# A change to a kernel

A Trainium2 kernel in Tile for eight cores. Each change is traced through the code before it is run; then its result is given, and at the end why.

## The kernel

This version passes the check below. Parts that the changes do not touch are left out, as marked.

~~~python
import random
import concourse.bass as bass
import concourse.tile as tile
from concourse import mybir
from concourse.masks import make_identity
from concourse.replica_groups import get_cc_xor_peer_info
BF = mybir.dt.bfloat16
F32 = mybir.dt.float32
AF = mybir.ActivationFunctionType
OP = mybir.AluOpType
AX = mybir.AxisListType
ET = mybir.EngineType
ALL = ("core_a", "core_b", "hbm")
NB = 4
# ... lines 15 to 20 stand in the diff
        "L0_xattn_Wq": (ALL, None),
        "L0_xattn_Wk": (ALL, None),
        "L0_xattn_Wv": (ALL, None),
    }
class Bank:
    def __init__(self, name, shape, dtype=F32):
        self.name, self.shape, self.dtype = name, shape, dtype
        self.users, self.t, self.idx = [], None, None
    def __getitem__(self, k):
        return self.t[k]
class Planner:
# ... lines 32 to 34 left out
    def arrive(self, key, t):
        self.ext[key] = t
    def op(self, alts, r=(), w=(), table=None, sets=None, lat=None, bias=0.0, batch=0, urgent=False):
        o = dict(alts=alts, r=list(r), w=list(w), preds=[], succs=[], table=table, sets=sets, lat=lat or {},
                 ready=0.0, bias=bias, batch=batch, urgent=urgent, i=len(self.ops))
        for k in o["r"]:
            if k in self.ext:
                o["ready"] = max(o["ready"], self.ext[k])
            elif k not in self.writers:
                raise KeyError(f"{k} has no writer")
            for p in self.writers.get(k, ()):
                if p not in o["preds"]:
                    o["preds"].append(p)
        for k in o["w"]:
            if isinstance(k, Bank):
                for p in self.writers.get(k, ()):
                    if p not in o["preds"]:
                        o["preds"].append(p)
            self.writers.setdefault(k, []).append(o["i"])
        for k in set(x for x in o["r"] + o["w"] if isinstance(x, Bank)):
            k.users.append(o["i"])
        for p in o["preds"]:
            self.ops[p]["succs"].append(o["i"])
        self.ops.append(o)
        return o
# ... lines 60 to 76 left out
    def plan(self, prio, hold):
# ... lines 78 to 94 left out
        while base:
            fb = sorted(banks[j] for j in range(self.nbanks) if holder[j] is None)
            cand = []
            for i, rd in base.items():
# ... lines 99 to 104 left out
                bt = fb[new - 1] if new else 0.0
                best = None
                for e, (d, fn) in o["alts"].items():
                    st = max(free[e], bt, rd[e])
                    for k in o["banks"]:
                        if k in touch and touch[k][1] != e:
                            st = max(st, touch[k][0] + self.lag(touch[k][1], e))
# ... lines 112 to 153 left out
    def search(self, goal, starts, steps, seed=1):
# ... lines 155 to 165 left out
        for _ in range(starts):
            w, hold = rnd.uniform(0, 8000), rnd.choice([2000, 4000, 8000, 16000])
            attempt([o["path"] + o["bias"] - w * o["batch"] + rnd.uniform(-500, 500) for o in self.ops], hold)
        for _ in range(steps):
# ... lines 170 to 177 left out
    def emit(self, plan, fill):
        order, place, end = plan[0], plan[1], plan[2]
        free = 0.0
        for i, e, st in order:
            o = self.ops[i]
            for k in o["banks"]:
                if k.t is None:
# ... lines 185 to 191 stand in the diff
def kernel(tc, ins, outs):
    nc = tc.nc
    with (
        tc.sbuf_pool(name="const", bufs=1) as cp,
        tc.psum_pool(name="ps", bufs=1) as ps,
    ):
        every = cp.tile([128, 2, 8, 32], BF, name="every")
        recv = [cp.tile([128, 8, 512], BF, name=f"recv{b}") for b in range(NB)]
        with tc.collective(
            replica_groups=[list(range(8))],
            shared_outs=[every[:]] + [r[:] for r in recv],
            sems=1 + NB,
        ) as cc:
            body(tc, nc, ins, outs[0], cp, ps, every, recv, cc)
def body(tc, nc, ins, out, cp, ps, every, recv, cc):
    V, A, P, T, S = nc.vector, nc.scalar, nc.gpsimd, nc.tensor, nc.sync
# ... lines 208 to 210 left out
    def sb(name, shape, dtype=BF):
        return cp.tile(shape, dtype, name=name)
    def rows(ap):
        return ap.rearrange("(p t) d -> p t d", t=2)
    def halves(ap):
        return ap.rearrange("p c (t i) -> p c t i", t=2)
    def flat(ap):
        return ap.rearrange("p a b -> p (a b)")
    def cast(dst, src, r, w, n, bf=False, psum=True, **kw):
        d = 70 + (n * (0.52 if bf else 1.04))
        op({"D": (d, lambda: V.tensor_copy(dst(), src())), "A": (70 + n * 0.8, lambda: A.copy(dst(), src()))}, r, w, **kw)
# ... lines 222 to 224 left out
    ident = sb("ident", [128, 128])
# ... lines 226 to 228 left out
    wl, wvl = sb("wl", [64, 256]), sb("wvl", [32, 256])
    S.dma_start(out=wl[0:32, :], in_=ins["L0_xattn_Wq"][:, :])
    pid = S.partition_id()
    A.dma_start(out=c0[:], in_=rows(ctx[0]))
    A.dma_start(out=x0[:], in_=rows(x[0]))
    A.dma_start(out=wl[32:64, :], in_=ins["L0_xattn_Wk"][:, :])
    P.dma_start(out=wvl[:], in_=ins["L0_xattn_Wv"][:, :])
    cb = [sb(f"cb{g}", [128, 2, 2, 256]) for g in range(2)]
    xb = [sb(f"xb{g}", [128, 2, 2, 256]) for g in range(2)]
    for g in range(2):
        for dst, src in ((cb, ctx), (xb, x)):
            S.dma_start(out=dst[g][:], in_=src[bass.ds(pid * NB + 2 * g, 2), :, :].rearrange("b (p t) d -> p b t d", t=2))
# ... lines 241 to 246 left out
    P.dma_start(out=vrow[0:4, :], in_=ins["L1_xattn_fc1_w"][:, :])
    for i, n in enumerate(early):
        P.dma_start(out=vrow[4 + i:5 + i, :], in_=ins["L1_xattn_" + n][:].unsqueeze(0))
    for i, n in enumerate(late):
        S.dma_start(out=vrow2[i:i + 1, :], in_=ins["L1_xattn_" + n][:].unsqueeze(0))
    S.dma_start(out=fc2n[:], in_=ins["L1_xattn_fc2_w"][:, :].rearrange("(c p) h -> p c h", p=128))
    S.dma_start(out=fb1[:], in_=ins["L1_xattn_fc1_b"][:].unsqueeze(0))
# ... lines 254 to 261 stand in the diff
    V.memset(v0[:], 1.0)
    epst = sb("epst", [128, 1], F32)
    V.memset(epst[:], EPS)
    avg = sb("avg", [128, 128])
    V.memset(avg[:], 1.0 / 256)
    navg = sb("navg", [128, 128])
# ... lines 268 to 277 stand in the diff
    W = sb("W", [128, 8, 15], F32)
    fb1z = sb("fb1z", [128, 4])
    cm = sb("cm", [128, 2, 256])
    LOW = -3000.0
    def center_const():
        P.memset(cm[:], -1.0 / 256)
        for c in range(2):
            P.tensor_tensor(cm[:, c, c * 128:(c + 1) * 128], cm[:, c, c * 128:(c + 1) * 128], ident[:], OP.add)
    G.arrive("pool", 4600)
    op({"P": (1250, center_const)}, ["ident", "pool"], ["cm"], bias=5000)
    def late_memsets():
        P.memset(V2[:], 1.0)
        P.memset(onesf[:], 1.0)
# ... lines 291 to 298 stand in the diff
            for c in range(2):
                for t in range(2):
                    T.transpose(bank[:, c, t, :], s[:, t, c * 128:(c + 1) * 128], ident[:])
        op({"PE": (262, f)}, list(r) + ["ident"], [bank], **kw)
    def mms(dur, f, r, bank, **kw):
        op({"PE": (dur, f)}, r, [bank], **kw)
    c0T, x0T = sb("c0T", [128, 2, 256]), sb("x0T", [128, 2, 256])
    for name, src, dst in (("c0", c0, c0T), ("x0", x0, x0T)):
# ... lines 307 to 355 stand in the diff
        for t in range(2):
            op({"D": (163, lambda dg=dg, m=m, t=t: V.tensor_scalar(dg[:, t, :], ident[:], m[:, t:t + 1], None, OP.mult)),
# ... lines 358 to 370 stand in the diff
        bo = Bank(f"o0{h}", [128, 2, 17])
        def f(bo=bo, p0=p0, h=h):
            for it in range(2):
                for jt in range(2):
                    T.matmul(bo[:, it, :], p0[:, jt, it * 128:(it + 1) * 128], v0[:, jt, h, :], start=jt == 0, stop=jt == 1)
        mms(85, f, [f"p0{h}", "v0"], bo)
        op({"D": (80, lambda bo=bo, h=h: V.reciprocal(rc0[:, :, h], bo[:, :, 16:17]))}, [bo], [f"rc0{h}"])
# ... lines 378 to 387 stand in the diff
            T.transpose(bvr[:, c, 0:7], vrow[:, c * 128:(c + 1) * 128], ident[:7, :7])
    mms(90, f, ["vrow", "ident"], bvr)
    col = sb("col", [128, 2, 7], F32)
    cast(lambda: col[:], lambda: bvr[:, :, 0:7], [bvr], ["col"], 14)
    bvr2 = Bank("tpw2", [128, 2, 8], BF)
    def f():
        for c in range(2):
            T.transpose(bvr2[:, c, 0:6], vrow2[:, c * 128:(c + 1) * 128], ident[:6, :6])
    mms(90, f, ["vrow2", "ident"], bvr2, bias=LOW)
    col2 = sb("col2", [128, 2, 6], F32)
    cast(lambda: col2[:], lambda: bvr2[:, :, 0:6], [bvr2], ["col2"], 12, bias=LOW)
    FC1 = col[:, :, 0:4]
    W1, W2, B2 = [col[:, :, 4 + i:5 + i] for i in range(3)]
    B1, W3, B3, G1, G2, FB2 = [col2[:, :, i:i + 1] for i in range(6)]
    w12 = sb("w12", [128, 2, 1], F32)
    op({"D": (75, lambda: V.scalar_tensor_tensor(w12[:], W1, 1.0 / 16, W2, OP.mult, OP.mult))}, ["col"], ["w12"])
    tw = sb("tw", [128, 2, 256])
    for c in range(2):
        op({"D": (196, lambda c=c: V.tensor_scalar(tw[:, c, :], cm[:, c, :], w12[:, c], None, OP.mult)),
            "A": (358, lambda c=c: A.activation(tw[:, c, :], cm[:, c, :], AF.Copy, scale=w12[:, c]))},
           ["cm", "w12"], ["tw"])
# ... lines 409 to 411 left out
        def f(bM=bM, c=c):
            T.matmul(bM[:], ident[:], tw[:, c, :], start=True, stop=False)
            for k in range(2):
                T.matmul(bM[:], navg[:], tw[:, k, :], start=False, stop=k == 1)
        mms(395, f, ["tw"], bM)
        cast(lambda c=c: M[:, c, :], lambda bM=bM: bM[:], [bM], ["M"], 256)
    r5 = sb("r5", [128, 2, 5])
    def f():
        V.tensor_tensor(r5[:, :, 0:4], FC1, W1.broadcast_to([128, 2, 4]), OP.mult)
        V.scalar_tensor_tensor(r5[:, :, 4:5], B2, 1.0 / 16, W1, OP.mult, OP.mult)
# ... lines 422 to 431 left out
    op({"D": (200, lambda: V.tensor_copy(tb5[:], w5[:, :, 4:5].broadcast_to([128, 2, 128]))),
        "P": (400, lambda: P.tensor_copy(tb5[:], w5[:, :, 4:5].broadcast_to([128, 2, 128])))}, ["w5"], ["tb5"])
    dw2 = sb("dw2", [128, 2, 128])
    for c in range(2):
        op({"P": (574, lambda c=c: P.tensor_scalar(dw2[:, c, :], ident[:], W2[:, c], None, OP.mult)),
            "D": (163, lambda c=c: V.tensor_scalar(dw2[:, c, :], ident[:], W2[:, c], None, OP.mult))},
           ["col"], ["dw2"], bias=LOW)
    LO2 = -4000.0
    b1r = sb("b1r", [128, 2, 128])
    op({"P": (400, lambda: P.tensor_copy(b1r[:], B1.broadcast_to([128, 2, 128])))}, ["col", "col2"], ["b1r"], bias=LO2)
    fc1b = sb("fc1b", [128, 2, 4])
    def f():
        P.tensor_copy(fc1b[:], FC1)
        P.tensor_copy(fb1z[0:1, :], fb1[:])
    op({"P": (280, f)}, ["col", "col2", "ones2", "fb1"], ["fc1b"], bias=LO2)
    bh = Bank("phb", [128, 4])
    def f():
        for c in range(2):
            T.matmul(bh[:], b1r[:, c, :], fc1b[:, c, :], start=c == 0, stop=False)
        T.matmul(bh[:], ones[:], fb1z[:], start=False, stop=True)
# ... lines 452 to 454 left out
    kT, Tb, xT, x1T = [], [], [], []
    for b in range(NB):
        BB, NBT = 0.0, b
        src = cb[b // 2][:, b % 2]
        sk = f"cb{b // 2}"
        st6 = sb(f"st6{b}", [128, 2, 6], F32)
        mv = sb(f"mv{b}", [128, 2, 2], F32)
# ... lines 462 to 472 left out
            op({"D": (163, lambda dr=dr, rs=rs, t=t: V.tensor_scalar(dr[:, t, :], ident[:], rs[:, t:t + 1], None, OP.mult)),
                "P": (574, lambda dr=dr, rs=rs, t=t: P.tensor_scalar(dr[:, t, :], ident[:], rs[:, t:t + 1], None, OP.mult))},
               [f"rs{b}"], [f"dr{b}"], bias=BB, batch=NBT)
        bu = Bank(f"u{b}", [128, 2, 2, 128])
        def f(bu=bu, src=src, dr=dr):
            for c in range(2):
                for t in range(2):
                    T.matmul(bu[:, c, t, :], src[:, t, c * 128:(c + 1) * 128], dr[:, t, :], start=True, stop=True)
        mms(262, f, [sk, f"dr{b}"], bu, bias=BB, batch=NBT)
        uT = sb(f"uT{b}", [128, 2, 256])
        cast(lambda uT=uT: halves(uT[:]), lambda bu=bu: bu[:], [bu], [f"uT{b}"], 512, bias=BB, batch=NBT)
        bk = Bank(f"k{b}", [128, 2, 256])
        def f(bk=bk, uT=uT):
            for c in range(2):
                for k in range(2):
                    T.matmul(bk[:, c, :], M[:, k, c * 128:(c + 1) * 128], uT[:, k, :], start=k == 0, stop=k == 1)
        mms(526, f, ["M", f"uT{b}"], bk, bias=BB, batch=NBT)
        k = sb(f"kT{b}", [128, 2, 256])
        cast(lambda k=k: k[:], lambda bk=bk: bk[:], [bk], [f"kT{b}"], 512, bias=BB, batch=NBT)
        kT.append(k)
        bb = Bank(f"tb{b}", [128, 256])
        def f(bb=bb, uT=uT):
            for c in range(2):
                T.matmul(bb[:], tb5[:, c, :], uT[:, c, :], start=c == 0, stop=c == 1)
        mms(262, f, ["tb5", f"uT{b}"], bb, bias=BB, batch=NBT)
        tb = sb(f"Tb{b}", [128, 256])
        cast(lambda tb=tb: tb[:], lambda bb=bb: bb[:], [bb], [f"Tb{b}"], 256, bias=BB, batch=NBT)
        Tb.append(tb)
        bv1 = Bank(f"v{b}", [128, 2, 4])
        def f(bv1=bv1, uT=uT):
            for t in range(2):
                for c in range(2):
                    T.matmul(bv1[:, t, :], uT[:, c, t * 128:(t + 1) * 128], w5[:, c, 0:4], start=c == 0, stop=c == 1)
        mms(85, f, ["w5", f"uT{b}"], bv1, bias=BB, batch=NBT)
        op({"D": (85, lambda b=b, bv1=bv1: V.tensor_tensor(V1[:, b, :, 0:4], bv1[:], hb[:].unsqueeze(1).broadcast_to([128, 2, 4]), OP.add))},
           [bv1, "hb"], [f"V1{b}"], bias=BB, batch=NBT)
# ... lines 509 to 516 stand in the diff
        P.tensor_copy(FT[:, :, 0:4], fc2n[:])
        P.tensor_copy(FT[:, :, 4:5], FB2)
        P.tensor_copy(FTb[:, :, 0:4], fc2n[:])
        P.tensor_copy(FTb[:, :, 4:5], FB2)
    op({"P": (520, f)}, ["col2", "fc2n"], ["FT"], bias=LO2)
    bf = Bank("pfb", [128, 5])
    def f():
        for c in range(2):
            T.matmul(bf[:], avg[:], FTb[:, c, :], start=c == 0, stop=c == 1)
    mms(40, f, ["FT"], bf, bias=LO2)
    fbs = sb("fbs", [128, 5], F32)
    cast(lambda: fbs[:], lambda: bf[:], [bf], ["fbs"], 5, bias=LO2)
    CM = sb("CM", [128, 2, 11], F32)
    pr = sb("pr", [128, 2, 55], F32)
    def f():
        P.tensor_tensor(CM[:, :, 0:5], FT[:], fbs[:].unsqueeze(1).broadcast_to([128, 2, 5]), OP.subtract)
        P.tensor_tensor(CM[:, :, 5:10], CM[:, :, 0:5], W3.broadcast_to([128, 2, 5]), OP.mult)
        P.tensor_copy(CM[:, :, 10:11], B3)
    op({"P": (450, f)}, ["FT", "fbs", "col2"], ["CM"], bias=LO2)
    def f():
        for c in range(2):
            P.tensor_tensor(
                pr[:, c, 0:25].rearrange("p (k l) -> p k l", k=5),
                CM[:, c, 0:5].unsqueeze(2).broadcast_to([128, 5, 5]),
                CM[:, c, 0:5].unsqueeze(1).broadcast_to([128, 5, 5]), OP.mult)
            P.tensor_tensor(
                pr[:, c, 25:50].rearrange("p (l k) -> p l k", l=5),
                CM[:, c, 5:10].unsqueeze(2).broadcast_to([128, 5, 5]),
                CM[:, c, 5:10].unsqueeze(1).broadcast_to([128, 5, 5]), OP.mult)
        P.tensor_tensor(pr[:, :, 50:55], CM[:, :, 5:10], CM[:, :, 10:11].broadcast_to([128, 2, 5]), OP.mult)
    op({"P": (900, f)}, ["CM"], ["pr"], bias=LO2)
    bsg = Bank("psg", [128, 55])
    def f():
        for c in range(2):
            T.matmul(bsg[:], onesf[:], pr[:, c, :], start=c == 0, stop=c == 1)
    mms(446, f, ["pr", "ones2"], bsg, bias=LO2)
    sig = sb("sig", [128, 55], F32)
    def f():
        V.tensor_scalar(sig[:, 0:25], bsg[:, 25:50], 1.0 / 16, None, OP.mult)
        V.tensor_scalar(sig[:, 25:50], bsg[:, 0:25], 1.0 / 256, None, OP.mult)
        V.tensor_scalar(sig[:, 50:55], bsg[:, 50:55], 1.0 / 16, None, OP.mult)
    op({"D": (330, f)}, [bsg], ["sig"], bias=LO2)
    g12 = sb("g12", [128, 2, 1], F32)
    tq = sb("tq", [128, 2, 6], F32)
    def f():
# ... lines 562 to 580 stand in the diff
        def f(ba=ba, c=c):
            for t in range(2):
                T.transpose(ba[:, t, :], every[:].rearrange("p t r e -> p t (r e)")[:, t, c * 128:(c + 1) * 128], ident[:])
        mms(132, f, ["every", "ident"], ba)
        cast(lambda c=c: aT[:, c, :].rearrange("p (t i) -> p t i", t=2), lambda ba=ba: ba[:], [ba], ["aT"], 256, bf=True)
    std = sb("std", [128, 8], F32)
    rstd = sb("rstd", [128, 8], F32)
    hp = sb("hp", [128, 8, 4], F32)
    af = every[:].rearrange("p t r e -> p (t r e)")
    for g, bl in enumerate(GROUPS):
        n = 2 * len(bl)
        bo = Bank(f"o1{g}", [128, n, 5])
        for b in bl:
            BB, NBT = 0.0, b
            sl = slice(2 * b, 2 * b + 2)
            br = Bank(f"xr{b}", [128, 2, 256])
            def f(br=br, b=b):
                T.matmul(flat(br[:]), ident[:], xb[b // 2][:, b % 2].rearrange("p t d -> p (t d)"), start=True, stop=False)
                T.matmul(flat(br[:]), ident[:], af, start=False, stop=True)
            mms(526, f, ["every", f"xb{b // 2}"], br, bias=BB, batch=NBT)
            st6 = sb(f"su{b}", [128, 2, 6], F32)
            mv = sb(f"mu{b}", [128, 2, 2], F32)
# ... lines 603 to 609 stand in the diff
               table="E", bias=BB, batch=NBT)
            op({"A": (97, lambda lv=lv, sl=sl: A.activation(std[:, sl], lv[:], AF.Exp, scale=0.5))}, [f"lw{b}"], [f"std{b}"],
               table="E", bias=BB, batch=NBT)
            op({"A": (97, lambda lv=lv, sl=sl: A.activation(rstd[:, sl], lv[:], AF.Exp, scale=-0.5))}, [f"lw{b}"], [f"rstd{b}"],
               table="E", bias=BB, batch=NBT)
            dg = sb(f"dg{b}", [128, 2, 128])
            for t in range(2):
                op({"D": (163, lambda dg=dg, b=b, t=t: V.tensor_scalar(dg[:, t, :], ident[:], std[:, 2 * b + t:2 * b + t + 1], None, OP.mult)),
                    "A": (293, lambda dg=dg, b=b, t=t: A.activation(dg[:, t, :], ident[:], AF.Copy, scale=std[:, 2 * b + t:2 * b + t + 1])),
                    "P": (574, lambda dg=dg, b=b, t=t: P.tensor_scalar(dg[:, t, :], ident[:], std[:, 2 * b + t:2 * b + t + 1], None, OP.mult))},
# ... lines 620 to 628 stand in the diff
                    for c in range(2):
                        T.matmul(bS[:, t, :], xt[:, c, t * 128:(t + 1) * 128], kT[b][:, c, :], start=t == 0 and c == 0, stop=False, skip_group_check=True)
            def f2(bS=bS, dg=dg, b=b):
                for t in range(2):
                    T.matmul(bS[:, t, :], dg[:, t, :], Tb[b][:], start=False, stop=True, skip_group_check=True)
            mms(526, f1, [f"x1T{b}", f"kT{b}"], bS, bias=BB, batch=NBT)
            mms(262, f2, [f"dg{b}", f"Tb{b}"], bS, bias=BB, batch=NBT)
# ... lines 636 to 638 left out
            op({"D": (598, lambda m=m, bS=bS: V.tensor_reduce(m[:], bS[:], AX.X, OP.max, negate=True))},
               [bS], [f"mr{b}"], bias=BB, batch=NBT)
            op({"D": (69, lambda m=m, sl=sl: V.tensor_tensor(m[:], m[:], rstd[:, sl], OP.mult))},
               [f"mr{b}", f"rstd{b}"], [f"m{b}"], bias=BB, batch=NBT)
            for t in range(2):
                op({"A": (451, lambda p=p, bS=bS, m=m, b=b, t=t: A.activation(
                    p[:, t, :], bS[:, t, :], AF.Exp, scale=rstd[:, 2 * b + t:2 * b + t + 1], bias=m[:, t:t + 1]))},
                   [bS, f"m{b}"], [f"p{b}{t}", f"p{b}"], table="E", bias=BB, batch=NBT)
                bp = Bank(f"pt{b}{t}", [128, 2, 128], BF)
                def f(bp=bp, p=p, t=t):
                    for c in range(2):
                        T.transpose(bp[:, c, :], p[:, t, c * 128:(c + 1) * 128], ident[:])
                mms(132, f, [f"p{b}{t}"], bp, bias=BB, batch=NBT)
                cast(lambda pT=pT, t=t: halves(pT[:])[:, :, t, :], lambda bp=bp: bp[:], [bp], [f"pT{b}{t}"], 256, bf=True, bias=BB, batch=NBT)
                def f(bo=bo, pT=pT, b=b, t=t, i=2 * (b - bl[0]) + t):
                    for jt in range(2):
                        T.matmul(bo[:, i, :], pT[:, jt, t * 128:(t + 1) * 128], V1[:, b, jt, :], start=jt == 0, stop=jt == 1)
                mms(45, f, [f"pT{b}{t}", f"V1{b}"], bo, bias=BB, batch=NBT)
        rc = sb(f"rc{g}", [128, n, 1], F32)
        gs = slice(2 * bl[0], 2 * bl[0] + n)
        op({"D": (90, lambda bo=bo, rc=rc: V.reciprocal(rc[:], bo[:, :, 4:5]))}, [bo], [f"rc{g}"], batch=bl[0])
        op({"D": (85, lambda bo=bo, rc=rc, n=n, gs=gs: V.tensor_tensor(hp[:, gs, :], bo[:, :, 0:4], rc[:].broadcast_to([128, n, 4]), OP.mult))},
           [bo, f"rc{g}"], [f"hp{g}"], batch=bl[0])
    for g, bl in enumerate(GROUPS):
        n = 2 * len(bl)
        sl = slice(2 * bl[0], 2 * bl[0] + n)
        GB, NBT = 0.0, bl[0]
        def cat(pre, bl=bl):
            return [f"{pre}{b}" for b in bl]
        op({"A": (1283, lambda: A.preload_act_table_set("gelu_and_others"))}, cat("p"), [f"tg{g}"], sets="G", table="E", bias=GB, batch=NBT)
        op({"A": (110, lambda sl=sl: A.activation(W[:, sl, 0:4], hp[:, sl, :], AF.Gelu))}, [f"hp{g}", f"tg{g}", "ones2"], [f"h1{g}"],
           table="G", bias=GB, batch=NBT)
        op({"A": (1283, lambda: A.preload_act_table_set(EXP_SET))}, [f"h1{g}"], [f"te{g}"], sets="E", table="G", bias=GB + 20000, batch=NBT)
# ... lines 672 to 674 left out
        rs3 = sb(f"rs3{g}", [128, n, 1], F32)
        GK = dict(bias=GB, batch=NBT)
        for lo, nm in ((5, "sh"), (0, "qh")):
            op({"D": (70 + 26 * n, lambda t1=t1, lo=lo, sl=sl, n=n: V.tensor_tensor(
                t1[:, :, lo:lo + 5], W[:, sl, 0:5].unsqueeze(2).broadcast_to([128, n, 5, 5]),
                sig[:, 5 * lo:5 * lo + 25].rearrange("p (k l) -> p k l", l=5).unsqueeze(1).broadcast_to([128, n, 5, 5]), OP.mult))},
               [f"h1{g}", "sig"], [f"t{nm}{g}"], **GK)
            op({"D": (70 + 26 * n, lambda t1=t1, lo=lo, sl=sl: V.tensor_reduce(W[:, sl, 5 + lo:10 + lo], t1[:, :, lo:lo + 5], AX.X, OP.add))},
               [f"t{nm}{g}"], [f"{nm}{g}"], **GK)
        op({"D": (90, lambda t2=t2, sl=sl: V.tensor_tensor(t2[:], W[:, sl, 10:15], W[:, sl, 0:5], OP.mult))}, [f"sh{g}", f"h1{g}"], [f"t2{g}"], **GK)
        op({"D": (90, lambda t2=t2, var3=var3: V.tensor_reduce(var3[:, :, 0], t2[:], AX.X, OP.add))}, [f"t2{g}"], [f"va{g}"], **GK)
        op({"D": (71, lambda var3=var3: V.tensor_scalar(var3[:], var3[:], 0.0, EPS, OP.max, OP.add))}, [f"va{g}"], [f"var3{g}"], **GK)
# ... lines 687 to 746 stand in the diff
            bo = Bank(f"o2{b}", [128, 2, 6])
            def f(bo=bo, pT=pT, b=b):
                for it in range(2):
                    for jt in range(2):
                        T.matmul(bo[:, it, :], pT[:, jt, it * 128:(it + 1) * 128], V2[:, b * 2 + jt, :], start=jt == 0, stop=jt == 1)
            mms(85, f, [f"p2{b}", f"V2{g}"], bo, bias=BB, batch=NBT)
            rc = sb(f"rd{b}", [128, 2, 1], F32)
# ... lines 754 to 767 stand in the diff
                bf_ = Bank(f"f{b}{t}", [128, 256])
                def f1(bf_=bf_, b=b, t=t):
                    for c in range(2):
# ... lines 771 to 779 stand in the diff
            ots.append(ot)
    def goal(end):
# ... lines 782 to 788 stand in the diff
        T.matmul(junk[:], warm[:, 0:128], warm[:], start=True, stop=True)
    with tc.manual_schedule(engines={ET.PE, ET.Activation, ET.DVE, ET.Pool}):
        G.emit(best[1], fill)
    for arm in tc.SwitchCoreId(engines=[ET.Pool, ET.SP], n=128):
        rank = arm.logical % 8
        if rank == 0:
# ... lines 795 to 802 stand in the diff
                    in_=recv[b][:, 1:8, :])
        else:
            peer = get_cc_xor_peer_info(arm.logical, rank, node_id_4=arm.node_id_4)
            for b in range(NB):
                cc.remote_dma(
                    recv[b][:, rank, :], ots[b][:].rearrange("p t d -> p (t d)"),
                    remote_sem=cc.sems[1 + b], pid=peer.peer_pid, routing_id=peer.peer_routing_id,
                    dma_engine_mask=peer.peer_dma_mask)
~~~

## The check

Each version is built for the chip and then run in the instruction-level simulator with its race detector on. The run must end, and the outputs must be finite and agree with the reference within bounds. A version can fail by a data race, a semaphore race, a deadlock, NaN or inf, wrong values, a read of memory that it has not written, or a refusal by the build. The simulator fills memory that was never written with NaN and refuses most reads of bytes that still belong to an earlier tile. Tile gives a tile its slot at its first write; tiles of one tag take their slots in the order in which the code first writes them, while other ready work may be reordered; a deadlock over slots is found when the kernel is built.

## Change 1, to the kernel above

~~~diff
--- before.py
+++ after.py
@@ -15,6 +15,7 @@
 EPS = 1e-5
 COLD = 5300.0
 GROUPS = [[0, 1], [2, 3]]
+DIRECT = [0]
 EXP_SET = "natural_log_exp_and_others"
 def input_shard_spec():
     return {
@@ -185,7 +186,7 @@
                     k.t = self.pool.tile(k.shape, k.dtype, name=k.name, tag=f"b{place[k]}")
             if e == "PE":
                 gap = st - free - (700 if free == 0.0 else 100 if st > COLD else 60)
-                for _ in range(int(max(0.0, gap) / 213 + 0.4) if st < COLD else int(max(0.0, gap) * 0.75 / 131)):
+                for _ in range(int(max(0.0, gap) / 213 + 0.4) if st < COLD else int(max(0.0, gap) * 0.9 / 131)):
                     fill()
                 free = end[i]
             o["alts"][e][1]()
@@ -254,8 +255,9 @@
     for k, t in dict(ident=2650, c0=2800, x0=3200, wl=3500, wv=4500, cb0=4700, xb0=5500, cb1=6300, xb1=7100, vrow=6600, vrow2=9500,
                      fc2n=9500, fb1=9500).items():
         G.arrive(k, t)
-    wT = sb("wT", [128, 2, 3, 128])
+    wT = sb("wT", [128, 2, 4, 32])
     V.memset(wT[:], 0.0)
+    wvT = sb("wvT", [128, 2, 32])
     ones = sb("ones", [128, 128])
     V.memset(ones[:], 1.0)
     v0 = sb("v0", [128, 2, 2, 17])
@@ -268,10 +270,10 @@
     V.memset(navg[:], -1.0 / 256)
     V1 = sb("V1", [128, NB, 2, 5])
     V.memset(V1[:], 1.0)
-    Z = sb("Z", [128, 8, 128])
+    Z = sb("Z", [128, NB, 4, 32])
     V.memset(Z[:], 0.0)
-    Baug = sb("Baug", [128, 8, 2, 128])
-    QT = sb("QT", [128, 2, 128])
+    Bg = [sb(f"Bg{g}", [128, 2, 2, len(bl), 32]) for g, bl in enumerate(GROUPS)]
+    QT = sb("QT", [128, 2, 2, 128])
     V.memset(QT[:], 0.0)
     V2 = sb("V2", [128, 8, 6])
     onesf = sb("onesf", [128, 128], F32)
@@ -291,8 +293,8 @@
         P.memset(W[:], 1.0)
         P.memset(fb1z[:], 0.0)
     op({"P": (450, late_memsets)}, ["ident", "pool"], ["ones2"], bias=LOW)
-    for b in range(NB):
-        op({"P": (450, lambda b=b: P.memset(Baug[:, 2 * b:2 * b + 2], 0.0))}, ["ident", "pool"], [f"Baug0{b}"], bias=LOW)
+    for g in range(len(GROUPS)):
+        op({"P": (250, lambda g=g: P.memset(Bg[g][:], 0.0))}, ["ident", "pool"], [f"Bg0{g}"], bias=LOW)
     def tr4(bank, src, r, **kw):
         def f():
             s = src()
@@ -307,49 +309,44 @@
         bk = Bank("tp" + name, [128, 2, 2, 128], BF)
         tr4(bk, lambda src=src: src, [name])
         cast(lambda dst=dst: halves(dst[:]), lambda bk=bk: bk[:], [bk], [name + "T"], 512, bf=True)
-    for key, src, n, s0 in (("wqk", wl, 64, 0), ("wv", wvl, 32, 2)):
+    for key, src, n in (("wqk", wl, 64), ("wv", wvl, 32)):
         bw = Bank("tp" + key, [128, 2, n], BF)
         def f(bw=bw, src=src, n=n):
             for c in range(2):
                 T.transpose(bw[:, c, :], src[:, c * 128:(c + 1) * 128], ident[:n, :n])
         op({"PE": (120, f)}, ["wl" if key == "wqk" else "wv", "ident"], [bw])
-        cast(lambda s0=s0, n=n: wT[:, :, s0:s0 + n // 32, 0:32], lambda bw=bw: bw[:].rearrange("p c (s e) -> p c s e", e=32),
-             [bw], [key + "T"], 2 * n, bf=True)
-    mask = sb("mask", [128, 2], F32)
-    for h in range(2):
-        op({"D": (80, lambda h=h: V.tensor_reduce(mask[:, h:h + 1], ident[:, 16 * h:16 * h + 16], AX.X, OP.add))}, ["ident"], ["mask"])
-    q0 = sb("q0", [128, 256])
-    k0 = [sb(f"k0{h}", [128, 256]) for h in range(2)]
-    for key, slot, dst, src, sk in (("q0", 0, q0, x0T, "x0T"), ("k00", 1, k0[0], c0T, "c0T"), ("k01", 1, k0[1], c0T, "c0T")):
-        bk = Bank("p" + key, [128, 256])
+        if key == "wqk":
+            cast(lambda: wT[:, :, :, 0:16], lambda bw=bw: bw[:].rearrange("p c (s e) -> p c s e", e=16), [bw], ["wqkT"], 128, bf=True)
+        else:
+            cast(lambda: wvT[:], lambda bw=bw: bw[:], [bw], ["wvT"], 64, bf=True)
+    q0, k0 = sb("q0", [64, 256]), sb("k0", [64, 256])
+    for key, slot, dst, src, sk in (("q0", 0, q0, x0T, "x0T"), ("k0", 2, k0, c0T, "c0T")):
+        bk = Bank("p" + key, [64, 256])
         def f(bk=bk, slot=slot, src=src):
             for c in range(2):
-                T.matmul(bk[:], wT[:, c, slot, :], src[:, c, :], start=c == 0, stop=c == 1)
+                T.matmul(bk[:], wT[:, c, slot:slot + 2, :].rearrange("p s e -> p (s e)"), src[:, c, :], start=c == 0, stop=c == 1)
         op({"PE": (262, f)}, [sk, "wqkT"], [bk])
         if key == "q0":
             op({"D": (331, lambda bk=bk: V.tensor_scalar(q0[:], bk[:], 0.25, None, OP.mult)),
                 "A": (264, lambda bk=bk: A.activation(q0[:], bk[:], AF.Copy, scale=0.25))}, [bk], ["q0"])
         else:
-            h = int(key[2])
-            op({"D": (392, lambda bk=bk, dst=dst, h=h: V.tensor_scalar(dst[:], bk[:], mask[:, h:h + 1], None, OP.mult)),
-                "A": (358, lambda bk=bk, dst=dst, h=h: A.activation(dst[:], bk[:], AF.Copy, scale=mask[:, h:h + 1]))},
-               [bk, "mask"], [key])
+            cast(lambda: k0[:], lambda bk=bk: bk[:], [bk], ["k0"], 256)
     bv = Bank("pv0", [128, 2, 32])
     def f():
         for t in range(2):
             for c in range(2):
-                T.matmul(bv[:, t, :], c0T[:, c, t * 128:(t + 1) * 128], wT[:, c, 2, 0:32], start=c == 0, stop=c == 1)
+                T.matmul(bv[:, t, :], c0T[:, c, t * 128:(t + 1) * 128], wvT[:, c, :], start=c == 0, stop=c == 1)
     mms(90, f, ["c0T", "wvT"], bv)
     cast(lambda: v0[:, :, :, 0:16], lambda: bv[:].rearrange("p t (h e) -> p t h e", h=2), [bv], ["v0"], 64)
     mine = sb("mine", [128, 2, 2, 16])
     rc0 = sb("rc0", [128, 2, 2, 1], F32)
     for h in range(2):
-        kk = f"k0{h}"
+        hh = slice(32 * h, 32 * h + 16)
         bs = Bank(f"s0{h}", [128, 2, 256])
-        def f(bs=bs, h=h):
-            for t in range(2):
-                T.matmul(bs[:, t, :], q0[:, t * 128:(t + 1) * 128], k0[h][:], start=True, stop=True)
-        mms(262, f, ["q0", kk], bs)
+        def f(bs=bs, hh=hh):
+            for t in range(2):
+                T.matmul(bs[:, t, :], q0[hh, t * 128:(t + 1) * 128], k0[hh, :], start=True, stop=True)
+        mms(262, f, ["q0", "k0"], bs)
         m = sb(f"m0{h}", [128, 2], F32)
         op({"D": (598, lambda bs=bs, m=m: V.tensor_reduce(m[:], bs[:], AX.X, OP.max, negate=True))}, [bs], [f"m0{h}"])
         dg = sb(f"dg0{h}", [128, 2, 128])
@@ -358,13 +355,13 @@
                 "A": (293, lambda dg=dg, m=m, t=t: A.activation(dg[:, t, :], ident[:], AF.Copy, scale=m[:, t:t + 1])),
                 }, [f"m0{h}"], [f"dg0{h}"])
         bt = Bank(f"st0{h}", [128, 2, 256])
-        def f1(bt=bt, h=h):
-            for t in range(2):
-                T.matmul(bt[:, t, :], k0[h][:, t * 128:(t + 1) * 128], q0[:], start=t == 0, stop=False, skip_group_check=True)
+        def f1(bt=bt, hh=hh):
+            for t in range(2):
+                T.matmul(bt[:, t, :], k0[hh, t * 128:(t + 1) * 128], q0[hh, :], start=t == 0, stop=False, skip_group_check=True)
         def f2(bt=bt, dg=dg):
             for t in range(2):
                 T.matmul(bt[:, t, :], ones[:], flat(dg[:]), start=False, stop=True, skip_group_check=True)
-        mms(262, f1, ["q0", kk], bt)
+        mms(262, f1, ["q0", "k0"], bt)
         mms(262, f2, [f"dg0{h}"], bt)
         p0 = sb(f"p0{h}", [128, 2, 256])
         op({"A": (478, lambda p0=p0, bt=bt: A.activation(p0[:], bt[:], AF.Exp))}, [bt], [f"p0{h}"], table="E")
@@ -378,10 +375,20 @@
         op({"D": (100, lambda bo=bo, h=h: V.tensor_tensor(mine[:, :, h], bo[:, :, 0:16], rc0[:, :, h].broadcast_to([128, 2, 16]), OP.mult))},
            [bo, f"rc0{h}"], [f"mine{h}"])
     def send():
-        inc = cc.remote_dma_broadcast_einops(
-            every[:], mine[:].rearrange("p t h e -> p t (h e)"), remote_sem=cc.sems[0], repeat="R p t e -> S p t R e")
-        cc.wait_inc(cc.sems[0], inc, acquire=[every[:]])
-    op({"P": (100, send)}, ["mine0", "mine1"], ["every"], lat={"*": 4200}, urgent=True)
+        src = mine[:].rearrange("p t h e -> p t (h e)")
+        for arm in tc.SwitchCoreId(engines=[ET.Pool], n=128):
+            rank = arm.logical % 8
+            total = 0
+            for x in (4, 5, 6, 7, 1, 2, 3):
+                peer = get_cc_xor_peer_info(arm.logical, x, node_id_4=arm.node_id_4)
+                cc.remote_dma(
+                    every[:, :, rank, :], src, remote_sem=cc.sems[0], pid=peer.peer_pid, routing_id=peer.peer_routing_id,
+                    dma_engine_mask=peer.peer_dma_mask)
+                back = get_cc_xor_peer_info(arm.logical - rank + (rank ^ x), x, node_id_4=arm.node_id_4)
+                total += bin(back.peer_dma_mask).count("1")
+            P.tensor_copy(every[:, :, rank, :], src)
+            cc.wait_inc(cc.sems[0], total, acquire=[every[:]])
+    op({"P": (100, send)}, ["mine0", "mine1"], ["every"], lat={"*": 3300}, urgent=True)
     bvr = Bank("tpv", [128, 2, 8], BF)
     def f():
         for c in range(2):
@@ -509,8 +516,11 @@
         bx = Bank(f"x{b}", [128, 2, 2, 128], BF)
         tr4(bx, lambda b=b: xb[b // 2][:, b % 2], [f"xb{b // 2}"], batch=b)
         xt = sb(f"xT{b}", [128, 2, 256])
-        cast(lambda xt=xt: halves(xt[:]), lambda bx=bx: bx[:], [bx], [f"xT{b}"], 512, bf=True, bias=BB, batch=NBT)
-        xT.append(xt)
+        if b in DIRECT:
+            xT.append(bx)
+        else:
+            cast(lambda xt=xt: halves(xt[:]), lambda bx=bx: bx[:], [bx], [f"xT{b}"], 512, bf=True, bias=BB, batch=NBT)
+            xT.append(xt)
     FT = sb("FT", [128, 2, 5], F32)
     FTb = sb("FTb", [128, 2, 5])
     def f():
@@ -562,19 +572,21 @@
         P.tensor_tensor(g12[:], G1, G2, OP.mult)
         P.tensor_tensor(tq[:, :, 0:5], FT[:], G2.broadcast_to([128, 2, 5]), OP.mult)
         P.tensor_tensor(tq[:, :, 5:6], B3, g12[:], OP.mult)
-        P.tensor_copy(QT[:, :, 0:4], tq[:, :, 0:4])
+        P.tensor_copy(QT[:, 0, :, 0:4], tq[:, :, 0:4])
         P.tensor_tensor(tq[:, :, 5:6], tq[:, :, 5:6], B2, OP.add)
-        P.tensor_tensor(QT[:, :, 4:5], tq[:, :, 5:6], tq[:, :, 4:5], OP.add)
-        P.tensor_tensor(QT[:, :, 5:10], CM[:, :, 5:10], g12[:].broadcast_to([128, 2, 5]), OP.mult)
-        P.tensor_copy(QT[:, :, 10:11], W2)
-    op({"P": (1200, f)}, ["FT", "CM", "col", "col2"], ["QT"], bias=LO2)
-    bq = Bank("pqt", [128, 2, 128], BF)
-    def f():
-        for c in range(2):
-            T.transpose(bq[:, c, :], QT[:, c, :], ident[:])
-    mms(90, f, ["QT"], bq, bias=LO2)
-    QR = sb("QR", [128, 256])
-    cast(lambda: QR[:], lambda: flat(bq[:]), [bq], ["QR"], 256, bf=True, bias=LO2)
+        P.tensor_tensor(QT[:, 0, :, 4:5], tq[:, :, 5:6], tq[:, :, 4:5], OP.add)
+        P.tensor_tensor(QT[:, 0, :, 5:10], CM[:, :, 5:10], g12[:].broadcast_to([128, 2, 5]), OP.mult)
+        P.tensor_copy(QT[:, 0, :, 10:11], W2)
+        P.tensor_copy(QT[:, 1, :, 32:43], QT[:, 0, :, 0:11])
+    op({"P": (1400, f)}, ["FT", "CM", "col", "col2"], ["QT"], bias=LO2)
+    bq = Bank("pqt", [128, 2, 2, 128], BF)
+    def f():
+        for t in range(2):
+            for c in range(2):
+                T.transpose(bq[:, t, c, :], QT[:, t, c, :], ident[:])
+    mms(262, f, ["QT"], bq, bias=LO2)
+    QR = sb("QR", [128, 2, 256])
+    cast(lambda: halves(QR[:]), lambda: bq[:], [bq], ["QR"], 512, bf=True, bias=LO2)
     aT = sb("aT", [128, 2, 256])
     for c in range(2):
         ba = Bank(f"ta{c}", [128, 2, 128], BF)
@@ -603,7 +615,7 @@
             for t in range(2):
                 op({"D": (340, lambda st6=st6, br=br, t=t: V.bn_stats(st6[:, t, :], br[:, t, :]))}, [br], [f"su{b}{t}"], bias=BB, batch=NBT)
                 op({"D": (75, lambda st6=st6, mv=mv, t=t: V.bn_aggr(mv[:, t, :], st6[:, t, :]))}, [f"su{b}{t}"], [f"mu{b}"], bias=BB, batch=NBT)
-            op({"P": (180, lambda mv=mv, sl=sl: P.tensor_scalar(Z[:, sl, 10:11], mv[:, :, 0:1], -1.0, None, OP.mult))},
+            op({"P": (180, lambda mv=mv, b=b: P.tensor_scalar(Z[:, b, 0:2, 10:11], mv[:, :, 0:1], -1.0, None, OP.mult))},
                [f"mu{b}"], [f"Z10{b}"], bias=BB + LOW, batch=NBT)
             lv = sb(f"lw{b}", [128, 2], F32)
             op({"A": (188, lambda lv=lv, mv=mv: A.activation(lv[:], mv[:, :, 1], AF.Ln, bias=epst[:]))}, [f"mu{b}"], [f"lw{b}"],
@@ -620,9 +632,13 @@
                    [f"std{b}"], [f"dg{b}"], bias=BB, batch=NBT)
             xt = sb(f"x1T{b}", [128, 2, 256])
             x1T.append(xt)
-            op({"D": (335, lambda xt=xt, b=b: V.tensor_tensor(xt[:], xT[b][:], aT[:], OP.add)),
-                "P": (1107, lambda xt=xt, b=b: P.tensor_tensor(xt[:], xT[b][:], aT[:], OP.add))},
-               [f"xT{b}", "aT"], [f"x1T{b}"], bias=BB, batch=NBT)
+            if b in DIRECT:
+                op({"D": (335, lambda xt=xt, b=b: V.tensor_tensor(halves(xt[:]), xT[b][:], halves(aT[:]), OP.add))},
+                   [xT[b], "aT"], [f"x1T{b}"], bias=BB, batch=NBT)
+            else:
+                op({"D": (335, lambda xt=xt, b=b: V.tensor_tensor(xt[:], xT[b][:], aT[:], OP.add)),
+                    "P": (1107, lambda xt=xt, b=b: P.tensor_tensor(xt[:], xT[b][:], aT[:], OP.add))},
+                   [f"xT{b}", "aT"], [f"x1T{b}"], bias=BB, batch=NBT)
             bS = Bank(f"s{b}", [128, 2, 256])
             def f1(bS=bS, xt=xt, b=b):
                 for t in range(2):
@@ -687,60 +703,68 @@
         op({"A": (97, lambda var3=var3, rs3=rs3: A.activation(rs3[:], var3[:], AF.Ln))}, [f"var3{g}"], [f"ln3{g}"], table="E", **GK)
         op({"A": (97, lambda rs3=rs3: A.activation(rs3[:], rs3[:], AF.Exp, scale=-0.5))}, [f"ln3{g}"], [f"rs3{g}"], table="E", **GK)
         aq = sb(f"aq{g}", [128, n, 10], F32)
-        def f(sl=sl, n=n, rs3=rs3, aq=aq):
-            V.tensor_tensor(aq[:], W[:, sl, 0:10], rs3[:].broadcast_to([128, n, 10]), OP.mult)
-        op({"D": (110, f)}, [f"rs3{g}", f"qh{g}"], [f"a1{g}"], bias=GB, batch=NBT)
-        def two(t, i):
+        q1 = sb(f"q1{g}", [128, n, 5], F32)
+        def two(i, bg=Bg[g]):
             u = 5 if i else 10
-            return t[:, :, i, 0:2 * u].rearrange("p n (u k) -> p n u k", u=2)[:, :, :, 0:5]
-        bg = Baug[:, sl]
-        op({x: (d, lambda e=e, bg=bg, aq=aq, n=n: e.tensor_copy(two(bg, 0), aq[:, :, 0:5].unsqueeze(2).broadcast_to([128, n, 2, 5])))
-            for x, e, d in (("D", V, 90), ("P", P, 156))}, [f"a1{g}"] + cat("Baug0"), [f"Bah{g}"], **GK)
-        op({x: (d, lambda e=e, bg=bg, aq=aq: e.tensor_tensor(bg[:, :, 0, 5:10], aq[:, :, 0:5], bg[:, :, 0, 0:5], OP.subtract))
+            return bg[:, i, :, :, 0:2 * u].rearrange("p t b (u k) -> p b t u k", u=2)[:, :, :, :, 0:5]
+        def dup(ap, n=n):
+            return spl(ap).unsqueeze(3).broadcast_to([128, n // 2, 2, 2, 5])
+        def spl(ap):
+            return ap.rearrange("p (b t) k -> p b t k", t=2)
+        def col5(i, k, bg=Bg[g]):
+            return bg[:, i, :, :, k:k + 5].rearrange("p t b k -> p b t k")
+        op({"D": (110, lambda sl=sl, n=n, rs3=rs3, aq=aq: V.tensor_tensor(aq[:], W[:, sl, 0:10], rs3[:].broadcast_to([128, n, 10]), OP.mult))},
+           [f"rs3{g}", f"qh{g}"], [f"a1{g}"], **GK)
+        sq = sig[:, 50:55].unsqueeze(1).broadcast_to([128, n, 5])
+        op({"D": (112, lambda two=two, dup=dup, aq=aq, sq=sq: V.tensor_tensor(two(1), dup(aq[:, :, 5:10]), dup(sq), OP.add))},
+           [f"a1{g}", f"Bg0{g}"], [f"Bqh{g}"], **GK)
+        op({x: (d, lambda e=e, aq=aq, q1=q1, sq=sq: e.tensor_tensor(q1[:], aq[:, :, 5:10], sq, OP.add)) for x, e, d in (("D", V, 90), ("P", P, 178))},
+           [f"a1{g}"], [f"q1{g}"], **GK)
+        op({"D": (90, lambda q1=q1, col5=col5, spl=spl: V.tensor_tensor(col5(1, 10), spl(q1[:]), col5(1, 0), OP.subtract))},
+           [f"q1{g}", f"Bqh{g}"], [f"Bq{g}"], **GK)
+        op({x: (d, lambda e=e, two=two, dup=dup, aq=aq: e.tensor_copy(two(0), dup(aq[:, :, 0:5]))) for x, e, d in (("D", V, 90), ("P", P, 156))},
+           [f"a1{g}", f"Bg0{g}"], [f"Bah{g}"], **GK)
+        op({x: (d, lambda e=e, col5=col5, spl=spl, aq=aq: e.tensor_tensor(col5(0, 5), spl(aq[:, :, 0:5]), col5(0, 0), OP.subtract))
             for x, e, d in (("D", V, 90), ("P", P, 178))}, [f"Bah{g}"], [f"Ba{g}"], **GK)
-        op({"D": (90, lambda aq=aq, n=n: V.tensor_tensor(aq[:, :, 5:10], aq[:, :, 5:10], sig[:, 50:55].unsqueeze(1).broadcast_to([128, n, 5]), OP.add))},
-           [f"a1{g}"], [f"q1{g}"], **GK)
-        op({"D": (90, lambda bg=bg, aq=aq, n=n: V.tensor_copy(two(bg, 1), aq[:, :, 5:10].unsqueeze(2).broadcast_to([128, n, 2, 5])))},
-           [f"q1{g}"] + cat("Baug0"), [f"Bqh{g}"], **GK)
-        op({"D": (90, lambda bg=bg, aq=aq: V.tensor_tensor(bg[:, :, 1, 10:15], aq[:, :, 5:10], bg[:, :, 1, 0:5], OP.subtract))},
-           [f"Bqh{g}"], [f"Bq{g}"], **GK)
         op({"P": (160, lambda sl=sl, aq=aq: P.tensor_copy(V2[:, sl, 0:5], aq[:, :, 0:5]))}, [f"a1{g}", "ones2"], [f"V2{g}"], bias=GB + LOW, batch=NBT)
-        op({"P": (180, lambda sl=sl, n=n: P.tensor_tensor(Z[:, sl, 0:5], W[:, sl, 0:5], std[:, sl].unsqueeze(2).broadcast_to([128, n, 5]), OP.mult))},
+        op({"P": (180, lambda sl=sl, bl=bl: P.tensor_tensor(
+            Z[:, bl[0]:bl[-1] + 1, 0:2, 0:5], W[:, sl, 0:5].rearrange("p (b t) k -> p b t k", t=2),
+            std[:, sl].rearrange("p (b t) -> p b t", t=2).unsqueeze(3).broadcast_to([128, len(bl), 2, 5]), OP.mult))},
            [f"h1{g}"] + cat("std"), [f"Z0{g}"], bias=GB + LOW, batch=NBT)
     ots = []
     for g, bl in enumerate(GROUPS):
+        ab = sb(f"abT{g}", [32 * len(bl), 2, 256])
+        for i in range(2):
+            bt = Bank(f"ab{g}{i}", [32 * len(bl), 2, 128], BF)
+            def f(bt=bt, bg=Bg[g], i=i):
+                for t in range(2):
+                    T.transpose(bt[:, t, :], bg[:, i, t].rearrange("p b x -> p (b x)"), ident[:])
+            mms(132, f, [f"Ba{g}" if i == 0 else f"Bq{g}"], bt, batch=bl[0])
+            cast(lambda ab=ab, i=i: ab[:, i, :].rearrange("p (t i) -> p t i", t=2), lambda bt=bt: bt[:], [bt], [f"ab{g}"], 256,
+                 bf=True, batch=bl[0])
         for b in bl:
             BB, NBT = 0.0, b
-            ab = sb(f"abT{b}", [128, 2, 256])
-            for i in range(2):
-                bt = Bank(f"ab{b}{i}", [128, 2, 128], BF)
-                def f(bt=bt, b=b, i=i):
-                    for t in range(2):
-                        T.transpose(bt[:, t, :], Baug[:, b * 2 + t, i, :], ident[:])
-                mms(132, f, [f"Ba{g}" if i == 0 else f"Bq{g}"], bt, bias=BB, batch=NBT)
-                cast(lambda ab=ab, i=i: ab[:, i, :].rearrange("p (t i) -> p t i", t=2), lambda bt=bt: bt[:], [bt], [f"ab{b}"], 256,
-                     bf=True, bias=BB, batch=NBT)
+            kr = slice(32 * (b - bl[0]), 32 * (b - bl[0]) + 15)
             bs = Bank(f"s2{b}", [128, 2, 256])
-            def f(bs=bs, ab=ab):
+            def f(bs=bs, ab=ab, kr=kr):
                 for t in range(2):
-                    T.matmul(bs[:, t, :], ab[:, 1, t * 128:(t + 1) * 128], ab[:, 0, :], start=True, stop=True)
-            mms(262, f, [f"ab{b}"], bs, bias=BB, batch=NBT)
+                    T.matmul(bs[:, t, :], ab[kr, 1, t * 128:(t + 1) * 128], ab[kr, 0, :], start=True, stop=True)
+            mms(262, f, [f"ab{g}"], bs, bias=BB, batch=NBT)
             m = sb(f"m2{b}", [128, 2], F32)
             dg = sb(f"dh{b}", [128, 2, 128])
-            for t in range(2):
-                op({"D": (336, lambda m=m, bs=bs, t=t: V.tensor_reduce(m[:, t:t + 1], bs[:, t, :], AX.X, OP.max, negate=True))},
-                   [bs], [f"m2{b}{t}"], bias=BB, batch=NBT)
+            op({"D": (598, lambda m=m, bs=bs: V.tensor_reduce(m[:], bs[:], AX.X, OP.max, negate=True))}, [bs], [f"m2{b}"], bias=BB, batch=NBT)
+            for t in range(2):
                 op({"D": (163, lambda dg=dg, m=m, t=t: V.tensor_scalar(dg[:, t, :], ident[:], m[:, t:t + 1], None, OP.mult)),
                     "A": (293, lambda dg=dg, m=m, t=t: A.activation(dg[:, t, :], ident[:], AF.Copy, scale=m[:, t:t + 1]))},
-                   [f"m2{b}{t}"], [f"dh{b}"], bias=BB, batch=NBT)
+                   [f"m2{b}"], [f"dh{b}"], bias=BB, batch=NBT)
             bst = Bank(f"st2{b}", [128, 2, 256])
-            def f1(bst=bst, ab=ab):
+            def f1(bst=bst, ab=ab, kr=kr):
                 for t in range(2):
-                    T.matmul(bst[:, t, :], ab[:, 0, t * 128:(t + 1) * 128], ab[:, 1, :], start=t == 0, stop=False, skip_group_check=True)
+                    T.matmul(bst[:, t, :], ab[kr, 0, t * 128:(t + 1) * 128], ab[kr, 1, :], start=t == 0, stop=False, skip_group_check=True)
             def f2(bst=bst, dg=dg):
                 for t in range(2):
                     T.matmul(bst[:, t, :], ones[:], flat(dg[:]), start=False, stop=True, skip_group_check=True)
-            mms(262, f1, [f"ab{b}"], bst, bias=BB - 300, batch=NBT)
+            mms(262, f1, [f"ab{g}"], bst, bias=BB - 300, batch=NBT)
             mms(262, f2, [f"dh{b}"], bst, bias=BB, batch=NBT)
             pT = sb(f"p2{b}", [128, 2, 256])
             op({"A": (478, lambda pT=pT, bst=bst: A.activation(pT[:], bst[:], AF.Exp))}, [bst], [f"p2{b}"], table="E", bias=BB, batch=NBT)
@@ -754,14 +778,13 @@
             op({"D": (77, lambda bo=bo, rc=rc: V.reciprocal(rc[:], bo[:, :, 5:6]))}, [bo], [f"rd{b}"], bias=BB, batch=NBT)
             op({"D": (71, lambda rc=rc, b=b: V.tensor_tensor(rc[:], rc[:], std[:, 2 * b:2 * b + 2].unsqueeze(2), OP.mult))},
                [f"rd{b}", f"std{b}"], [f"re{b}"], bias=BB, batch=NBT)
-            op({"D": (79, lambda bo=bo, rc=rc, b=b: V.tensor_tensor(Z[:, 2 * b:2 * b + 2, 5:10], bo[:, :, 0:5], rc[:].broadcast_to([128, 2, 5]), OP.mult))},
+            op({"D": (79, lambda bo=bo, rc=rc, b=b: V.tensor_tensor(Z[:, b, 0:2, 5:10], bo[:, :, 0:5], rc[:].broadcast_to([128, 2, 5]), OP.mult))},
                [bo, f"re{b}"], [f"Z5{b}"], bias=BB, batch=NBT)
-            zT = sb(f"zT{b}", [128, 2, 128])
-            for t in range(2):
-                bz = Bank(f"z{b}{t}", [128, 128], BF)
-                op({"PE": (66, lambda bz=bz, i=2 * b + t: T.transpose(bz[:], Z[:, i, :], ident[:]))},
-                   [f"Z5{b}", f"Z0{g}", f"Z10{b}"], [bz], bias=BB, batch=NBT)
-                cast(lambda zT=zT, t=t: zT[:, t, :], lambda bz=bz: bz[:], [bz], [f"zT{b}{t}"], 128, bf=True, bias=BB, batch=NBT)
+            zT = sb(f"zT{b}", [128, 128])
+            bz = Bank(f"z{b}", [128, 128], BF)
+            op({"PE": (66, lambda bz=bz, b=b: T.transpose(bz[:], Z[:, b].rearrange("p q x -> p (q x)"), ident[:]))},
+               [f"Z5{b}", f"Z0{g}", f"Z10{b}"], [bz], bias=BB, batch=NBT)
+            cast(lambda zT=zT: zT[:], lambda bz=bz: bz[:], [bz], [f"zT{b}"], 128, bf=True, bias=BB, batch=NBT)
             ot = sb(f"ot{b}", [128, 2, 256])
             for t in range(2):
                 i = 2 * b + t
@@ -771,9 +794,9 @@
                         T.matmul(bf_[:, c * 128:(c + 1) * 128], x1T[b][:, c, t * 128:(t + 1) * 128], dw2[:, c, :],
                                  start=c == 0, stop=False, skip_group_check=True)
                 def f2(bf_=bf_, zT=zT, t=t):
-                    T.matmul(bf_[:], zT[:, t, :], QR[:], start=False, stop=True, skip_group_check=True)
+                    T.matmul(bf_[:], zT[:], QR[:, t, :], start=False, stop=True, skip_group_check=True)
                 mms(131, f1, [f"x1T{b}", "dw2", f"p2{b}"], bf_, bias=BB - 600, batch=NBT)
-                mms(131, f2, [f"zT{b}{t}", "QR"], bf_, bias=BB, batch=NBT)
+                mms(131, f2, [f"zT{b}", "QR"], bf_, bias=BB, batch=NBT)
                 op({"A": (358, lambda ot=ot, bf_=bf_, t=t, i=i: A.activation(ot[:, t, :], bf_[:], AF.Copy, scale=rstd[:, i:i + 1])),
                     "D": (392, lambda ot=ot, bf_=bf_, t=t, i=i: V.tensor_scalar(ot[:, t, :], bf_[:], rstd[:, i:i + 1], None, OP.mult))},
                    [bf_, f"rstd{b}"], [f"ot{b}"], bias=BB, batch=NBT)
@@ -782,7 +805,7 @@
         t = 0.0
         for b in range(NB):
             done = max(end[i] for i in G.writers[f"ot{b}"])
-            t = max(done + 4300.0, t) + 2950.0
+            t = max(done + 4300.0, t) + 2750.0
         return t
     best = G.search(goal, 60, 800)
     def fill():
@@ -795,8 +818,10 @@
             total = sum(
                 bin(get_cc_xor_peer_info(arm.logical + r, r, node_id_4=arm.node_id_4).peer_dma_mask).count("1")
                 for r in range(1, 8))
+            own = [[0, 1], [2], [3], []]
             for b in range(NB):
-                S.dma_start(out=rows(out[b]), in_=ots[b][:])
+                for o in own[b]:
+                    S.dma_start(out=rows(out[o]), in_=ots[o][:])
                 cc.wait_inc(cc.sems[1 + b], total, acquire=[recv[b][:]])
                 S.dma_start(
                     out=out[:, :, :].rearrange("(r b) (p t) d -> b p r (t d)", b=NB, t=2)[b][:, 1:8, :],
~~~

### Trace

1. The main hunks, in order.
- `DIRECT = [0]` is added, and the PE filler factor goes from 0.75 to 0.9.
- `wT` becomes [128,2,4,32], and `wvT` [128,2,32] is new.
- `Z` becomes [128,4,4,32], `Baug` becomes two `Bg[g]` of [128,2,2,2,32], and `QT` becomes [128,2,2,128].
- The `Bg` memsets move to one per group.
- The layer-0 head masks go; heads sit at partitions 0:16 and 32:48 of `q0` and `k0`.
- `send` becomes seven `cc.remote_dma` calls plus a local copy.
- `xT[0]` stays in PSUM.
- `QT`/`QR` gain a t axis.
- The `Bg` build, the layer-1 transposes, `s2`/`st2`, `Z`/`zT` and the final matmul are re-indexed.
- Rank 0 reorders its own stores.

2. Weights. `bw` for `wqk` is [128,2,64]; split with e=16 it gives s=4, matching `wT[:, :, :, 0:16]`. Slots 0 and 1 are the q heads, slots 2 and 3 the k heads. `V.memset(wT[:], 0.0)` fills columns 16:32. `wT[:, c, slot:slot+2, :]` is 64 columns, so `bk` [64,256] fits and its rows 16:32 are zero. `wvT` gets all 32 columns from its cast, so it needs no memset, and the key "wvT" that `pv0` reads is written by that cast.

3. Layer-0 scores. For h=0 `hh` is 0:16, for h=1 it is 32:48. Both operands start at the same partition, a legal multiple of 32, and K is 16. In `st0`, f1 opens the bank with `start=t == 0` and M=128, which clears the bits of all four quadrants. Its t=1 matmul finds clear bits and overwrites; f2 adds.
Could f1 for h=1 and f2 collide as different row tiles? The Trainium skill's PSUM page reports that error for different row tiles of one tiling mode. f2 has K=128 and so spans every row, which is not a second tile of f1's small mode. The case of mixed modes is not spelled out there, so a small doubt stays.

4. `send`. For rank 3, x=4: the peer is rank 7, and the slot written there is `every[:, :, 3, :]`. `back` is computed for core `arm.logical - 3 + 7`, which is the sender whose mask drives this core's increment. The sum over the seven x values counts one popcount per sender, as the closing block does for rank 0 with its r values. `P.tensor_copy(every[:, :, rank, :], src)` fills the remaining slot, so all eight slots are written before `wait_inc` acquires the tile. `mine` is not rewritten afterwards. The count closes on `total += bin(back.peer_dma_mask).count("1")`.

5. `DIRECT`. `xT[0]` is the Bank itself. The add lists `[xT[b], "aT"]` as reads, so `k.users` holds the bank until then. It offers only "D", which is right since GpSimd cannot read PSUM. `V.tensor_tensor(halves(xt[:]), xT[b][:], halves(aT[:]), OP.add)` has one PSUM input and free dims 2,2,128, three in all. Axes are p,c,t,i on every operand.

6. `QT` and `Z`. Rows 0:11 serve t=0 through `QT[:, 0]`, rows 32:43 serve t=1 through `QT[:, 1, :, 32:43]`; the rest is zero. `bq[:, t, c, :]` goes to `QR[:, t, c*128+i]`. `Z[:, b]` flattens to 128 columns with t at 32t, so `zT` rows 0:11 and 32:43 meet the right rows of `QR[:, t, :]`, and the other t's rows meet zeros. `V.memset(Z[:], 0.0)` covers blocks 2 and 3.

7. `Bg` values. With i=0, `two` covers columns 0:5 and 10:15, and `col5(0, 5)` covers 5:10 with the residue. With i=1, `two` covers 0:5 and 5:10, and `col5(1, 10)` the residue of `q1`. The product over 15 rows is hi·hi + lo·hi + hi·lo, as before. `kr` is 0:15 or 32:47, the same start on both operands. The transposed source `bg[:, i, t]` is [128,64], giving `bt[:, t, :]` of [64,128]. Values and rows agree.

8. Are the `Bg` operands legal for their instructions? The deciding line is `V.tensor_tensor(two(1), dup(aq[:, :, 5:10]), dup(sq), OP.add)`. The output is [128, b=2, t=2, u=2, k=5]. In `Bg[g]` the strides are t 64, b 32, u 5, k 1. The first input has strides b 20, t 10, u 0, k 1. The second has b 0, t 0, u 0, k 1.
So there are four free dims besides the partition. Can they fold to three? In the output b(32) outside t(64) does not fold. Swapping to t,b folds the output to four steps of 32, but the input's 10 and 20 then do not fold. u,k folds in the output to ten, but the input's u step is 0. No joint fold exists for all three operands.

9. What tensor_tensor can carry. The Trainium skill's page on DVE scalar operands names its layout `s3s3d3_tt`, three 3-D patterns. Whether the three include the partition is settled by the running code: `W[:, sl, 0:5].unsqueeze(2).broadcast_to([128, n, 5, 5])`, with free dims n=4,5,5, is a tensor_tensor input of three free dims. So three free dims is the form, and the SBUF page says the partitions come from a separate channel count. The new add has four, with no joint fold. The neighbouring `e.tensor_copy(two(0), dup(...))` also has four, but it is a one-source copy, and a 4-D layout is the general form the SBUF page names. The old code had `two` with n,u,k only, three dims, and only in tensor_copy. This fault does not depend on any schedule. The remaining uncertainty is whether the builder splits such an instruction; nothing printed shows that.

10. Other new tensor_tensor operands: `col5` is b,t,k, three; `q1` is n,k; Pool's `Z` write is b,t,k, three. All fit.

11. Stores. `own = [[0,1],[2],[3],[]]` writes each of outputs 0 to 3 once, and these lie apart from the `1:8` blocks. The wait for `ots[1]` before `cc.sems[1]` depends on no remote arrival but those on `cc.sems[0]`. The planner lines are left out, so the placement with one longer-held bank cannot be checked.

12. Weighing. Indices, values, semaphore counts and stores agree. The one operand that does not fit is the fused `Bqh` add with four unfoldable free dims in an instruction of 3-D patterns, met at build. Mixed row tiles in one bank rank well behind. The forecast is a refusal by the build, with some room for a builder that accepts the pattern.

Verdict before the run: the build refuses it (chance of passing: 39 in 100).

### Result

The version was refused by the build.

~~~text
AssertionError: expected contiguous dims after the partition dim: ap=[[512, 128], [256, 2], [1, 32]]
~~~

## Why change 1 failed

Another version passed the same check. Against the failing version:

~~~diff
--- before.py
+++ after.py
@@ -196,7 +196,7 @@
         tc.sbuf_pool(name="const", bufs=1) as cp,
         tc.psum_pool(name="ps", bufs=1) as ps,
     ):
-        every = cp.tile([128, 2, 8, 32], BF, name="every")
+        every = cp.tile([128, 8, 32, 2], BF, name="every")
         recv = [cp.tile([128, 8, 512], BF, name=f"recv{b}") for b in range(NB)]
         with tc.collective(
             replica_groups=[list(range(8))],
@@ -338,7 +338,7 @@
                 T.matmul(bv[:, t, :], c0T[:, c, t * 128:(t + 1) * 128], wvT[:, c, :], start=c == 0, stop=c == 1)
     mms(90, f, ["c0T", "wvT"], bv)
     cast(lambda: v0[:, :, :, 0:16], lambda: bv[:].rearrange("p t (h e) -> p t h e", h=2), [bv], ["v0"], 64)
-    mine = sb("mine", [128, 2, 2, 16])
+    mine = sb("mine", [128, 2, 16, 2])
     rc0 = sb("rc0", [128, 2, 2, 1], F32)
     for h in range(2):
         hh = slice(32 * h, 32 * h + 16)
@@ -372,21 +372,21 @@
                     T.matmul(bo[:, it, :], p0[:, jt, it * 128:(it + 1) * 128], v0[:, jt, h, :], start=jt == 0, stop=jt == 1)
         mms(85, f, [f"p0{h}", "v0"], bo)
         op({"D": (80, lambda bo=bo, h=h: V.reciprocal(rc0[:, :, h], bo[:, :, 16:17]))}, [bo], [f"rc0{h}"])
-        op({"D": (100, lambda bo=bo, h=h: V.tensor_tensor(mine[:, :, h], bo[:, :, 0:16], rc0[:, :, h].broadcast_to([128, 2, 16]), OP.mult))},
+        op({"D": (100, lambda bo=bo, h=h: V.tensor_tensor(mine[:, h].rearrange("p e t -> p t e"), bo[:, :, 0:16], rc0[:, :, h].broadcast_to([128, 2, 16]), OP.mult))},
            [bo, f"rc0{h}"], [f"mine{h}"])
     def send():
-        src = mine[:].rearrange("p t h e -> p t (h e)")
+        src = mine[:].rearrange("p h e t -> p (h e) t")
         for arm in tc.SwitchCoreId(engines=[ET.Pool], n=128):
             rank = arm.logical % 8
             total = 0
             for x in (4, 5, 6, 7, 1, 2, 3):
                 peer = get_cc_xor_peer_info(arm.logical, x, node_id_4=arm.node_id_4)
                 cc.remote_dma(
-                    every[:, :, rank, :], src, remote_sem=cc.sems[0], pid=peer.peer_pid, routing_id=peer.peer_routing_id,
+                    every[:, rank], src, remote_sem=cc.sems[0], pid=peer.peer_pid, routing_id=peer.peer_routing_id,
                     dma_engine_mask=peer.peer_dma_mask)
                 back = get_cc_xor_peer_info(arm.logical - rank + (rank ^ x), x, node_id_4=arm.node_id_4)
                 total += bin(back.peer_dma_mask).count("1")
-            P.tensor_copy(every[:, :, rank, :], src)
+            P.tensor_copy(every[:, rank], src)
             cc.wait_inc(cc.sems[0], total, acquire=[every[:]])
     op({"P": (100, send)}, ["mine0", "mine1"], ["every"], lat={"*": 3300}, urgent=True)
     bvr = Bank("tpv", [128, 2, 8], BF)
@@ -592,13 +592,13 @@
         ba = Bank(f"ta{c}", [128, 2, 128], BF)
         def f(ba=ba, c=c):
             for t in range(2):
-                T.transpose(ba[:, t, :], every[:].rearrange("p t r e -> p t (r e)")[:, t, c * 128:(c + 1) * 128], ident[:])
+                T.transpose(ba[:, t, :], every[:].rearrange("p r e t -> p (r e) t")[:, c * 128:(c + 1) * 128, t], ident[:])
         mms(132, f, ["every", "ident"], ba)
         cast(lambda c=c: aT[:, c, :].rearrange("p (t i) -> p t i", t=2), lambda ba=ba: ba[:], [ba], ["aT"], 256, bf=True)
     std = sb("std", [128, 8], F32)
     rstd = sb("rstd", [128, 8], F32)
     hp = sb("hp", [128, 8, 4], F32)
-    af = every[:].rearrange("p t r e -> p (t r e)")
+    af = every[:].rearrange("p r e t -> p t (r e)")
     for g, bl in enumerate(GROUPS):
         n = 2 * len(bl)
         bo = Bank(f"o1{g}", [128, n, 5])
@@ -608,7 +608,7 @@
             br = Bank(f"xr{b}", [128, 2, 256])
             def f(br=br, b=b):
                 T.matmul(flat(br[:]), ident[:], xb[b // 2][:, b % 2].rearrange("p t d -> p (t d)"), start=True, stop=False)
-                T.matmul(flat(br[:]), ident[:], af, start=False, stop=True)
+                T.matmul(br[:], ident[:], af, start=False, stop=True)
             mms(526, f, ["every", f"xb{b // 2}"], br, bias=BB, batch=NBT)
             st6 = sb(f"su{b}", [128, 2, 6], F32)
             mv = sb(f"mu{b}", [128, 2, 2], F32)
~~~

The refused operand is the destination in `every[:, :, rank, :], src, remote_sem=cc.sems[0]`. With `every` as [128, 2, 8, 32], a partition row holds 2·8·32 = 512 elements. Fixing `rank` leaves t at step 256, count 2, and e at step 1, count 32. That is the printed `ap=[[512, 128], [256, 2], [1, 32]]`: two runs of 32 separated by the other ranks' slots. The message supplies the rule: dims after the partition must be contiguous. Neither a skill page nor the printed code states it. The message names no line, but this pattern matches that operand exactly. `P.tensor_copy(every[:, :, rank, :], src)` writes the same pattern, but it comes later, and strided compute outputs such as `P.tensor_copy(QT[:, 0, :, 0:4], tq[:, :, 0:4])` stand in the version that passed.

The passing kernel filled the same split slots, but through `cc.remote_dma_broadcast_einops(...)`. Its own `cc.remote_dma` calls wrote `recv[b][:, rank, :]`, one run of 512. The change moved the strided slot onto the stricter call.

The repair makes `every` [128, 8, 32, 2], so `every[:, rank]` is one run of 64. `mine` becomes [128, 2, 16, 2], so `src` has the same e, t order. The t axis becomes innermost, with step 1, and the readers walk (r e) at step 2: `[:, c * 128:(c + 1) * 128, t]` for the transposes, and `af` as `p t (r e)` in `T.matmul(br[:], ident[:], af, ...)`. This cures the fault; the check is not bypassed.

On a chip. The build refuses this version, so no program exists and nothing reaches a chip.

The trace in hindsight. The outcome was reached by a wrong cause. Step 8, which calls the `Bqh` add "The deciding line", step 9, "three free dims is the form", and step 12, "The one operand that does not fit is the fused `Bqh` add", are false. The `Bqh` add does have four unfoldable free dims, but no repair hunk touches it and the other version passed with it, so the builder accepts it. The operand that does not fit is the `remote_dma` destination, [256, 2] and [1, 32]. Step 4 named it, as `every[:, :, 3, :]`, and counted its slots, yet never formed its strides. Step 9 rested on a guess about the builder. The pass also shows that step 11's placement builds, and that the check reports nothing for step 3's mixed row tiles; whether a chip accepts those is not shown.

To carry over. When a send into a shared SBUF tile moves from a broadcast helper to `cc.remote_dma`, write out the strides of each slot: everything after the partition dim must be one contiguous run.
